# A change to a kernel

A Trainium2 kernel in raw Bass. Each change is traced through the code before it is run; then its result is given, and at the end why.

## The inputs

From the reference program:

~~~python
kernel_name = 'mk_decoder_preln_d1_seqx_r4_9d57a5'
~~~

The reference program's inputs, by name, type and shape:

~~~text
x: float32 [8, 256, 1024]
ctx_4096: float32 [8, 256, 1024]
L0_attn_Win: float32 [128, 1024]
L0_attn_bin: float32 [128]
L0_attn_ln1_w: float32 [4, 128]
L0_attn_ln1_b: float32 [4, 128]
L0_attn_phz_re: float32 [4, 128]
L0_attn_phz_im: float32 [4, 128]
L0_attn_lc_re: float32 [4, 128]
L0_attn_lc_im: float32 [4, 128]
L0_attn_sc_lin: float32 [4, 128]
L0_attn_ln2_w: float32 [4, 128]
L0_attn_ln2_b: float32 [4, 128]
L0_attn_W1: float32 [4, 512, 128]
L0_attn_b1: float32 [4, 512]
L0_attn_W2: float32 [4, 128, 512]
L0_attn_b2: float32 [4, 128]
L0_attn_lnl_w: float32 [128]
L0_attn_lnl_b: float32 [128]
L0_attn_Wout: float32 [1024, 128]
L0_attn_bout: float32 [1024]
L0_xattn_conv_w: float32 [1, 2, 7]
L0_xattn_bn_gamma: float32 [1]
L0_xattn_bn_beta: float32 [1]
L0_ffn_gate_w: float32 [1024, 8]
L0_ffn_expert_w: float32 [8, 1024, 1024]
~~~

## The kernel

This version passes the check below. Parts that the changes do not touch are left out, as marked.

~~~python
from contextlib import ExitStack
import concourse.bass as bass
from concourse import mybir
F32 = mybir.dt.float32
I32 = mybir.dt.int32
U32 = mybir.dt.uint32
BF16 = mybir.dt.bfloat16
ALU = mybir.AluOpType
ACT = mybir.ActivationFunctionType
AX = mybir.AxisListType
ds = bass.ds
P = 128
BANK = 512
EPS = 1e-5
FLT_MAX = 3.4028234663852886e38
# ... lines 16 to 19 left out
def decoder_kernel(nc, x, ctx_map, w_in, b_in, ln1_w, ln1_b, phz_re, phz_im, lc_re, lc_im, sc_lin, ln2_w, ln2_b,
                   w1, b1, w2, b2, lnl_w, lnl_b, w_out, b_out, conv_w, bn_gamma, bn_beta, gate_w, expert_w, out):
    B, S, D = x.shape
# ... lines 23 to 25 left out
    E = gate_w.shape[1]
    N = B * S
    NT = N // P
    KD = D // P
# ... lines 30 to 39 left out
    SLOTS = 2 * N // P + E - 1
    IN_FLIGHT = 3
    QP = 32
    QK = P // QP
    QD = D // QK
    NMISC = 3
    TAPS = conv_w.shape[2]
# ... lines 47 to 53 stand in the diff
            return ctx.enter_context(nc.sbuf_tensor(name, shape, dt))
        def sem(name):
            return ctx.enter_context(nc.semaphore(name))
        X = sb("X", [P, NT, D])
        Xf = X[:, :, :].rearrange("p t d -> p (t d)")
        T = sb("T", [P, KD, N])
        Tf = T[:, :, :].rearrange("p k n -> p (k n)")
        M = sb("M", [P, KD, N], mybir.dt.bfloat16)
        H = sb("H", [P, N])
        nat = sb("nat", [P, TPC, D])
        natf = nat[:, :, :].rearrange("p u d -> p (u d)")
        fin = sb("fin", [P, 2, CW])
# ... lines 66 to 72 stand in the diff
        pos_half = sb("pos_half", [P, NT])
        late = sb("late", [P, 2 * D])
        wout_t, bout_b = late[:, 0:D], late[:, D:2 * D]
        gate = sb("gate", [P, KD, E])
# ... lines 77 to 103 left out
        iota_lane = sb("iota_lane", [P, P])
        iota_slot = sb("iota_slot", [P, SLOTS])
        rev_e = sb("rev_e", [P, NT, E])
        step_t = sb("step_t", [P, E, NT])
        later_t = sb("later_t", [P, E * NT])
        tok1 = sb("tok1", [P, NT])
        spare = sb("spare", [P, 1])
        quarter = sb("quarter", [P, 1])
# ... lines 112 to 117 left out
        const_ready = sem("const_ready")
        set_pe = sem("set_pe")
# ... lines 120 to 126 stand in the diff
        io_step = io[:, 384:512].rearrange("p (e t) -> p e t", e=E)
        io_tok, io_spare, io_part = io[:, 512:528], io[:, 528:529], io[:, 529:530]
        held = sem("held")
        def hold(eng, done, n):
            eng.wait_ge(done, n)
            eng.sem_inc(held, 1)
# ... lines 133 to 138 left out
        def load_row(sp, t):
            if t >= RQ + EARLY:
                sp.wait_ge(x1_done, 2 * (t - RQ) + 2)
            sp.dma_start(X[:, t, :], x2d[t * P:(t + 1) * P, :]).then_inc(x_in[t % RQ], 16)
# ... lines 143 to 164 left out
        def ln_stats(dve, m, t):
# ... lines 166 to 168 left out
            v.bn_stats(st6[:, u, 6:12], X[:, t, BANK:D]).then_inc(ln_stat, 1)
# ... lines 170 to 285 left out
        with nc.Block() as block:
# ... lines 287 to 347 left out
            def _(pool):
# ... lines 349 to 386 left out
                def turn_out(v):
                    hold(pool, scanned, v + 1)
                    g.tensor_tensor(by_seq(b_buf, v), by_seq(b_buf, v), sin_t[:, v // CH:v // CH + 1, :].to_broadcast([P, BPC, S]), ALU.mult).then_inc(b_back, 1)
# ... lines 390 to 434 left out
                g.memset(ident[:, :], 0.0).then_inc(const_ready, 1)
                g.memset(ones[:, :], 1.0).then_inc(const_ready, 1)
                g.memset(ewide[:, :], 0.0).then_inc(const_ready, 1)
# ... lines 438 to 447 stand in the diff
                g.iota(io_lane, [[1, P]], base=0, channel_multiplier=0).then_inc(const_ready, 1)
                g.iota(io_slot, [[1, SLOTS]], base=0, channel_multiplier=0).then_inc(const_ready, 1)
                g.iota(io_rev, [[0, NT], [-1, E]], base=E, channel_multiplier=0).then_inc(const_ready, 1)
                g.iota(io_step, [[0, E], [P, NT]], base=0, channel_multiplier=0).then_inc(const_ready, 1)
                g.iota(io_tok, [[P, NT]], base=1, channel_multiplier=1).then_inc(const_ready, 1)
                g.iota(io_spare, [[0, 1]], base=N + 1, channel_multiplier=1).then_inc(const_ready, 1)
                g.iota(io_part, [[0, 1]], base=0, channel_multiplier=1).then_inc(const_ready, 1)
# ... lines 455 to 459 left out
                for dst, val in ((c_low, LOW), (c_width, HIGH - LOW), (c_one, 1.0), (c_aim, AIM_S), (c_inv, -1.0)):
                    ins = g.memset(dst, val)
                ins.then_inc(sel_pool, 1)
# ... lines 463 to 487 left out
            def _(pe):
# ... lines 489 to 540 left out
                def back(v, first, last):
                    if first == 0:
                        pe.wait_ge(w2_set, v // CH + 1)
                        if v >= 1:
                            pe.wait_ge(h_out, v)
                    for t in range(first, last):
                        pe.wait_ge(hid_act, v * FT + t + 1)
                        mm = nc.tensor.matmul(bank[OB][:, :], w2c[v // CH % 2][:, t, :], hid[:, v % 2, t, :], start=(t == 0), stop=(t == FT - 1))
                    if last == FT:
                        mm.then_inc(o_mm, 1)
                def fill(b, n):
# ... lines 552 to 599 left out
                def embed(q):
# ... lines 601 to 604 left out
                        embedded(t)
                    pe.wait_ge(e_rt, q + 1)
# ... lines 607 to 613 stand in the diff
                nc.tensor.matmul(bank[1][:, 0:NL], center[:, :], layer_par[:, :, B2], start=True, stop=True)
                nc.tensor.matmul(bank[1][:, NL:NL + 1], center[:, :], block_par[:, 0:1], start=True, stop=True).then_inc(set_pe, 1)
# ... lines 616 to 666 left out
            def _(act):
# ... lines 668 to 680 left out
                def copies(b, n):
# ... lines 682 to 684 left out
                    a.activation(tile_y(b, slice(2 * n, 2 * n + 2)), bank[TURN][:, :].rearrange("p (k s) -> p k s", k=2), ACT.Copy,
                                 scale=-1.0).then_inc(ctx_set, 1)
# ... lines 687 to 791 left out
            def _(dve):
# ... lines 793 to 906 left out
                n_link = [0]
                def link(ins):
                    n_link[0] += 1
                    ins.then_inc(set_dve, 1)
                    dve.wait_ge(set_dve, n_link[0])
                def x_stats(q):
                    for u in range(TPC):
# ... lines 914 to 916 left out
                        v_.bn_stats(st6[:, u, 6:12], x_row(t)[:, BANK:D]).then_inc(e_stat, 1)
# ... lines 918 to 928 left out
                def banded(ins):
                    n_band[0] += 1
                    ins.then_inc(tab_dve, 1)
                    dve.wait_ge(tab_dve, n_band[0])
                def taps(c):
                    if c == 0:
                        dve.wait_ge(ld_misc, NMISC * 16)
                    banded(v_.tensor_scalar(band[:, c, :], ewide[:, 0:3 * P], convw[:, c * TAPS:c * TAPS + 1], None, ALU.mult))
# ... lines 937 to 943 stand in the diff
                link(v_.tensor_copy(layer_par[:, :, B1:B1 + FT], bank[0][:, 40:56].rearrange("p (l t) -> p l t", l=NL)))
# ... lines 945 to 948 left out
                v_.bn_stats(st6[:, 0, 6:12], nat[:, 0, BANK:D]).then_inc(win_cent, 1)
# ... lines 950 to 952 left out
                v_.tensor_scalar(nat[:, 0, :], nat[:, 0, :], mv[:, 0, 0:1], None, ALU.subtract).then_inc(win_cent, 1)
# ... lines 954 to 1070 left out
            def _(sp):
                missed = sp.value_load(off_i[0:1, 0:1], min_val=0, max_val=P)
                with sp.If(missed > 0):
                    sp.sem_inc(all_tp, 1)
                    with sp.Fori(0, B) as b:
                        sp.wait_ge(all_tp, b + 1)
                        sp.dma_start(cin_all, ctx_map[ds(b, 1), :, :].rearrange("a (h p) l -> p (a h) l", p=P)).then_inc(all_in, 16)
            @block.tensor
            def _(pe):
                missed = pe.value_load(off_i[0:1, 0:1], min_val=0, max_val=P)
                with pe.If(missed > 0):
                    with pe.Fori(0, B) as b:
                        pe.wait_ge(all_in, b * 16 + 16)
                        pe.wait_ge(all_w, b * 5 + 1)
                        for k in range(KD):
                            for h in range(CT):
                                mm = nc.tensor.transpose(bank[k // 2][:, (k % 2) * S + h * P:(k % 2) * S + (h + 1) * P],
                                                         cin_all[:, h, k * P:(k + 1) * P], ident[:, :])
                        mm.then_inc(all_tp, 1)
# ... lines 1090 to 1115 left out
        KU = KD // 2
# ... lines 1117 to 1125 left out
        logits = sb("logits", [P, NT, E])
# ... lines 1127 to 1147 left out
        def in_late(*shape):
# ... lines 1149 to 1154 left out
            flat = late[:, lo - n:lo]
# ... lines 1156 to 1165 left out
        g_part = in_late(E)
        known = in_late(NT, E)
# ... lines 1168 to 1173 stand in the diff
        wslot = Tf.rearrange("p (w k n) -> p w k n", w=2, k=KD)
        out_init = sem("out_init")
        w_in_sem = [sem(f"w_in{w}") for w in range(2)]
        nrm_st = [sem(f"nrm_st{u}") for u in range(2)]
        gmul, gm_first, gm_done, back_mm, x2_done = (sem(n) for n in ("gmul", "gm_first", "gm_done", "back_mm", "x2_done"))
        l_mm, l_set, ln_nb, p1_cp, p1_tp, gs_mm = (sem(n) for n in ("l_mm", "l_set", "ln_nb", "p1_cp", "p1_tp", "gs_mm"))
        BACK, P1_BANK, P2_BANK = (0, 1, 6, 7), 2, 3
# ... lines 1181 to 1188 left out
        def wait_gated(eng, b, n):
            if b == 0:
                eng.wait_ge(gm_first, n + 1)
            else:
                eng.wait_ge(gm_done, 2 * (b - 1) + n + 1)
        with nc.Block() as block:
            @block.sync
            def _(sp):
                for t in range(EARLY, NT):
                    load_row(sp, t)
                for b in range(B):
                    for h in range(CT):
                        t = b * CT + h
# ... lines 1202 to 1209 stand in the diff
                    sp.dma_start(wslot[:, w, :, :], expert_src(w)).then_inc(w_in_sem[w], 16)
            @block.gpsimd
            def _(pool):
                for t in range(NT):
                    ln_pow(pool, 0, t)
                pool.wait_ge(g_dve, 7)
                nc.gpsimd.tensor_tensor(grs[:, :], gvar[:, :], neg_half[:, 0:2], ALU.pow).then_inc(g_pool, 1)
                for n in range(2):
                    gated_half(nc.gpsimd, 1, n, pool.wait_ge).then_inc(gm_done, 1)
                for b in range(B):
                    if b + 2 < B:
                        for n in range(2):
                            gated_half(nc.gpsimd, b + 2, n, pool.wait_ge).then_inc(gm_done, 1)
                    for h in range(CT):
                        ln_pow(pool, 1, b * CT + h)
            @block.tensor
            def _(pe):
# ... lines 1227 to 1259 left out
                nc.tensor.matmul(bank[1][:, 0:2], ones[:, :], gsum[:, :], start=True, stop=True).then_inc(g_pe, 1)
                pe.wait_ge(g_dve, 6)
                nc.tensor.matmul(bank[6][:, 0:2], ones[:, :], gsum[:, :], start=True, stop=True).then_inc(g_pe, 1)
                first_part(pe, 2, KU, KD)
                first_part(pe, 3, 0, KU)
                def back(b):
                    for n in range(2):
                        wait_gated(pe, b, n)
                        for h in range(CT):
                            if b > 0:
                                pe.wait_ge(x2_done, 4 * (b - 1) + 2 * n + h + 1)
                            for j in range(KU):
                                mm = nc.tensor.transpose(bank[BACK[2 * h + n]][:, j * P:(j + 1) * P], T[:, n * KU + j, b * S + h * P:b * S + (h + 1) * P], ident[:, :])
                            mm.then_inc(back_mm, 1)
                def first_turned(c):
                    pe.wait_ge(p1_cp, c + 1)
                    for u in range(GROUP // P):
                        t = c * (GROUP // P) + u
                        mm = nc.tensor.transpose(bank[P1_BANK][:, t * E:(t + 1) * E], by_expert[c % 2][:, u * P:(u + 1) * P], ident[0:E, 0:E])
                    mm.then_inc(p1_tp, 1)
                def second_part(b):
                    if b == 0:
                        pe.wait_ge(p1_cp, 2)
                    for h in range(CT):
                        t = CT * b + h
                        for k in range(KD):
                            mm = nc.tensor.matmul(bank[P2_BANK][:, t * E:(t + 1) * E], T[:, k, t * P:(t + 1) * P], gate[:, k, :], start=(k == 0), stop=(k == KD - 1))
                    mm.then_inc(l_mm, 1)
                back(0)
                first_part(pe, 3, KU, KD)
# ... lines 1290 to 1302 stand in the diff
                def copies(b, first, last):
                    for k in range(first, last):
                        act.wait_ge(x1_tp, (CT * b + 1) * KU + k // 2 + 1)
                        a.activation(T[:, k, b * S:(b + 1) * S], bank[TB[k // 2]][:, (k % 2) * S:(k % 2 + 1) * S], ACT.Copy,
                                     accum_out=totals[:, k, b:b + 1]).then_inc(t_set, 1)
                def sums(n):
# ... lines 1309 to 1312 left out
                    for k in range(KU):
                        ins = a.activation(junk[k], crux[n % 2][:, k, :], ACT.Copy, accum_out=pooled[:, 1, 0, h * KU + k, b:b + 1])
                    ins.then_inc(cr_sum, 1)
# ... lines 1316 to 1328 left out
                def gates_of(b):
                    if b >= 2:
                        act.sem_inc(held, 1)
                        wait_gated(act, b - 2, 1)
                        act.sem_inc(held, 1)
                    else:
                        hold(act, g_dve, 11)
                    for k in range(KD):
                        ins = a.activation(gsel[b % 2][:, k, :], M[:, k, b * S:(b + 1) * S], ACT.Identity,
                                           scale=z[:, 0, k * B + b:k * B + b + 1], bias=z[:, 1, k * B + b:k * B + b + 1])
                        if k % KU == KU - 1:
                            ins.then_inc(gmul, 1)
                def normed(t):
# ... lines 1342 to 1345 left out
                    a.activation(by_quarter[h], X[:, t, :].rearrange("p (k i a) -> p k i a", i=QK, k=KD), ACT.Identity,
                                 scale=rstd_of(1, t), bias=back_of(1, t)).then_inc(ln_out, 1)
                gates_of(0)
                gates_of(1)
                for b in range(B):
                    if b + 2 < B:
                        gates_of(b + 2)
# ... lines 1353 to 1360 stand in the diff
                def crucial(n):
                    hold(dve, t_set, (n // CT) * KD + (n % CT + 1) * KU)
# ... lines 1363 to 1365 left out
                    for k in range(KU):
                        ins = v.tensor_tensor_reduce(crux[n % 2][:, k, :], unit(T, n)[:, k, :], unit(M, n)[:, k, :], 1.0, -FLT_MAX, ALU.mult, ALU.max,
                                                     pool_at(0, n)[:, k:k + 1])
                    ins.then_inc(cr_mul, 1)
                def maxima(n):
# ... lines 1371 to 1373 left out
                    for k in range(KU):
                        ins = v.tensor_tensor_reduce(rest[:, k, :], unit(T, n)[:, k, :], crux[n % 2][:, k, :], 1.0, -FLT_MAX, ALU.subtract, ALU.max,
                                                     pool_at(1, n)[:, k:k + 1])
                    ins.then_inc(re_max, 1)
                def normed(t):
# ... lines 1379 to 1381 left out
                    v.tensor_scalar(ring[t % 2], X[:, t, :], mean_of(0, t), rstd_of(0, t), ALU.subtract, ALU.mult).then_inc(ln_out, 1)
# ... lines 1383 to 1393 left out
                dve.wait_ge(t_set, KD * B)
                dve.wait_ge(cr_sum, UNITS)
                hold(dve, re_max, UNITS)
                v.tensor_tensor(avg[1], totals, avg[0], ALU.subtract).then_inc(av_set, 1)
# ... lines 1398 to 1401 left out
                n_link = [0]
                def link(ins):
                    n_link[0] += 1
                    ins.then_inc(g_dve, 1)
                    dve.wait_ge(g_dve, n_link[0])
# ... lines 1407 to 1425 left out
                def then(ins):
                    n_then[0] += 1
                    ins.then_inc(l_set, 1)
                    dve.wait_ge(l_set, n_then[0])
                def over_e(ap):
                    return ap.unsqueeze(2).to_broadcast([P, NT, E])
# ... lines 1432 to 1455 left out
                def behind(b):
                    for h in range(CT):
                        back_shift(CT * b + h)
                for b in range(B):
# ... lines 1460 to 1466 left out
                    if b == 2:
                        dve.wait_ge(gs_mm, 1)
                        then(v.tensor_copy(g_all, bank[P1_BANK][:, NT * E:NT * E + E]))
                        dve.wait_ge(p1_tp, 4)
                        then(v.tensor_tensor(std, ve_all(0), rs_all(0), ALU.mult))
# ... lines 1472 to 1633 stand in the diff
        xgt = [Xf[:, (3 + u) * D:(4 + u) * D].rearrange("p (k n) -> p k n", k=KD) for u in range(IN_FLIGHT)]
        xg_blocks = [xg[u].rearrange("p (c k a) -> p c k a", c=QK, k=KD) for u in range(IN_FLIGHT)]
        xgt_blocks = [xgt[u].rearrange("p k (c b) -> p c k b", c=QK) for u in range(IN_FLIGHT)]
# ... lines 1637 to 1639 left out
        col_s = [sb(f"col_s{u}", [P, QK], U32) for u in range(IN_FLIGHT)]
        col_d = [sb(f"col_d{u}", [P, 1], U32) for u in range(IN_FLIGHT)]
        col_p = [sb(f"col_p{u}", [P, 1]) for u in range(IN_FLIGHT)]
# ... lines 1643 to 1654 stand in the diff
                        sp.wait_ge(tile_mm, used)
                        sp.dma_start(wslot[:, w, :, :], expert_w[ds(i * 2 + w + 2, 1), :, :].rearrange("a (k p) n -> p (a k) n", p=P)).then_inc(w_in_sem[w], 16)
                    for w in range(2):
                        sp.wait_ge(w_in_sem[w], i * 16 + 32)
                        sp.sem_inc(w_ready, 1)
            @block.gpsimd
            def _(pool):
# ... lines 1662 to 1667 left out
                def scatter(j, u, first=False):
# ... lines 1669 to 1672 left out
                    pool.sem_inc(held, 1)
                    g.indirect_dma_start(out=out[:, :], out_offset=bass.IndirectOffsetOnAxis(ap=col_d[u][:, 0:1], axis=0),
# ... lines 1675 to 1681 stand in the diff
                    gather(IN_FLIGHT + u, u)
                    scatter(u, u, first=u == 0)
# ... lines 1684 to 1697 left out
            def _(pe):
                def products(i, u):
# ... lines 1700 to 1706 left out
                    for n in range(2):
                        for k in range(KD):
                            mm = nc.tensor.matmul(bank[2 * u + n][:, :], xgt[u][:, k, :],
# ... lines 1710 to 1715 stand in the diff
                used = pe.value_load(end_i[0:1, E - 1:E], min_val=1, max_val=SLOTS + 1)
# ... lines 1717 to 1720 left out
            def _(act):
                def first_half(j, u):
                    act.wait_ge(y_mm, j + 1)
                    act.wait_ge(cols_set, j + 1)
                    nc.scalar.activation(yv[u][:, 0:BANK], bank[2 * u][:, :], ACT.Copy, scale=col_p[u][:, 0:1]).then_inc(y_act, 1)
                act.sem_inc(y_act, IN_FLIGHT)
                with act.Fori(0, ITER) as i:
                    for u in range(IN_FLIGHT):
                        first_half(i * IN_FLIGHT + u, u)
                used = act.value_load(end_i[0:1, E - 1:E], min_val=1, max_val=SLOTS + 1)
                for u, j in enumerate(LAST):
                    with act.If(used > j + 1):
                        first_half(j, u)
            @block.vector
            def _(dve):
# ... lines 1736 to 1741 left out
                def sources(j, u):
                    if not isinstance(j, int) or j >= IN_FLIGHT:
                        dve.wait_ge(xg_tp, j - IN_FLIGHT + 1)
                    v.tensor_copy(col_s[u][:, :], src_i[:, ds(j, 1), :].rearrange("p a c -> p (a c)")).then_inc(src_set, 1)
                def columns(j, u):
                    v.tensor_copy(col_d[u][:, :], dst_i[:, ds(j, 1)])
                    v.tensor_copy(col_p[u][:, :], pair_p[:, ds(j, 1)]).then_inc(cols_set, 1)
                def second_half(j, u):
                    dve.wait_ge(cols_set, j + 1)
                    dve.wait_ge(tile_mm, j + 2)
                    v.tensor_scalar(yv[u][:, BANK:D], bank[2 * u + 1][:, :], col_p[u][:, 0:1], None, ALU.mult).then_inc(y_dve, 1)
# ... lines 1753 to 1758 stand in the diff
                    sources(u + IN_FLIGHT, u)
# ... lines 1760 to 1808 left out
~~~

## The check

Each version is built for the chip and then run in the instruction-level simulator with its race detector on. The run must end, and the outputs must be finite and agree with the reference within bounds. A version can fail by a data race, a semaphore race, a deadlock, NaN or inf, wrong values, a read of memory that it has not written, or a refusal by the build. The simulator fills memory that was never written with NaN and refuses most reads of bytes that still belong to an earlier tile.

## Change 1, to the kernel above

~~~diff
--- before.py
+++ after.py
@@ -47,7 +47,7 @@
     HALF = TAPS // 2
     assert DM == P and SLOTS % IN_FLIGHT == 0 and D == 2 * BANK
     x2d = x.rearrange("b s d -> (b s) d")
-    x_nrm = nc.dram_tensor("x_nrm", [N, D], F32, kind="Internal").ap()
+    x_nrm = nc.dram_tensor("x_nrm", [N + 1, D], F32, kind="Internal").ap()
     ctx = ExitStack()
     with ctx:
         def sb(name, shape, dt=F32):
@@ -66,7 +66,7 @@
         bank = [ctx.enter_context(nc.psum_tensor(f"bank{i}", [P, BANK], F32)) for i in range(8)]
         ident = sb("ident", [P, P])
         ones = sb("ones", [P, P])
-        utri = sb("utri", [P, P])
+        upto_neg = sb("upto_neg", [P, P])
         center = sb("center", [P, P])
         inv_col = sb("inv_col", [P, 1])
         neg_half = sb("neg_half", [P, NT])
@@ -120,7 +120,6 @@
         set_act = sem("set_act")
         set_dve = sem("set_dve")
         set_pool = sem("set_pool")
-        NCONST = 9
         io = Tf[:, 0:1024].bitcast(I32)
         io_lane, io_slot = io[:, 0:P], io[:, 128:128 + SLOTS]
         io_rev = io[:, 256:384].rearrange("p (t e) -> p t e", e=E)
@@ -438,10 +437,11 @@
                 g.memset(inv_col[:, :], 1.0 / P).then_inc(const_ready, 1)
                 g.memset(neg_half[:, :], -0.5).then_inc(const_ready, 1)
                 g.memset(pos_half[:, :], 0.5).then_inc(const_ready, 1)
-                pool.wait_ge(const_ready, 6)
+                g.memset(upto_neg[:, :], 0.0).then_inc(const_ready, 1)
+                pool.wait_ge(const_ready, 7)
                 g.affine_select(out=ident[:, :], in_=ident[:, :], compare_op=ALU.not_equal, fill=1.0, base=0,
                                 pattern=[[-1, P]], channel_multiplier=1).then_inc(const_ready, 1)
-                g.affine_select(out=utri[:, :], in_=ones[:, :], compare_op=ALU.is_gt, fill=0.0, base=0,
+                g.affine_select(out=upto_neg[:, :], in_=upto_neg[:, :], compare_op=ALU.is_gt, fill=-1.0, base=0,
                                 pattern=[[1, P]], channel_multiplier=-1).then_inc(const_ready, 1)
                 g.affine_select(out=ewide[:, :], in_=ewide[:, :], compare_op=ALU.not_equal, fill=1.0, base=-(P + HALF),
                                 pattern=[[1, 3 * P + TAPS - 1]], channel_multiplier=-1).then_inc(const_ready, 1)
@@ -607,7 +607,7 @@
                     if q > 0:
                         pe.wait_ge(e_bcs, q)
                     spread(q, ZB, e_bc)
-                pe.wait_ge(const_ready, 9)
+                pe.wait_ge(const_ready, 10)
                 pe.wait_ge(ld_rows, 14 * 16)
                 nc.tensor.transpose(bank[0][:, 0:59], rows_raw[0:59, :], ident[0:59, 0:59]).then_inc(set_pe, 1)
                 pe.wait_ge(set_dve, 4)
@@ -937,7 +937,7 @@
                     for j in range(1, TAPS):
                         w_ = convw[:, c * TAPS + j:c * TAPS + j + 1]
                         banded(v_.scalar_tensor_tensor(band[:, c, :], ewide[:, j:j + 3 * P], w_, band[:, c, :], ALU.mult, ALU.add))
-                dve.wait_ge(const_ready, 16)
+                dve.wait_ge(const_ready, 17)
                 link(v_.tensor_scalar(center[:, :], ident[:, :], -1.0 / P, None, ALU.add))
                 dve.wait_ge(set_pe, 1)
                 link(v_.tensor_copy(layer_par[:, :, 0:6], bank[0][:, 0:24].rearrange("p (k l) -> p l k", k=6)))
@@ -1168,6 +1168,70 @@
         shift = in_late(NT, E)
         g_dve, g_pe, g_pool, g_act = (sem(n) for n in ("g_dve", "g_pe", "g_pool", "g_act"))
         CNT = D * B
+        Mf = M[:, :, :].rearrange("p k n -> p (k n)").bitcast(F32)
+        xo = 0
+        def small(*shape, dt=F32):
+            nonlocal xo
+            n = 1
+            for s in shape:
+                n *= s
+            xo += n
+            assert xo <= KD * N // 2
+            flat = Mf[:, xo - n:xo]
+            names = "abc"[:len(shape)]
+            return (flat if dt == F32 else flat.bitcast(dt)).rearrange(f"p ({' '.join(names)}) -> p {' '.join(names)}", **dict(zip(names, shape)))
+        best = small(2, NT)
+        hot = small(2, NT, E)
+        eq = small(NT, E)
+        first = small(NT)
+        masked = small(NT, E)
+        either = small(E, NT)
+        e2 = small(NT)
+        prob = small(2, NT)
+        prefix = small(E, NT)
+        full = small(E, NT)
+        need = small(E)
+        ends = small(E + 1)
+        begin, end = ends[:, 0:E], ends[:, 1:E + 1]
+        place = small(NT, E)
+        pos_i = small(2, NT, dt=I32)
+        lane_i = small(2, NT, dt=I32)
+        slot_i = small(2, NT, dt=I32)
+        lane = small(2, NT)
+        past = small(E, SLOTS)
+        who = small(SLOTS)
+        who_i = small(SLOTS, dt=I32)
+        odd_i = small(SLOTS, dt=I32)
+        ready_i = small(SLOTS, dt=I32)
+        end_i = small(E, dt=I32)
+        WIDE = SLOTS + SLOTS % 2
+        def small16(*shape):
+            n = 1
+            for s in shape:
+                n *= s
+            flat = small(n // 2).bitcast(BF16)
+            names = "abc"[:len(shape)]
+            return flat.rearrange(f"p ({' '.join(names)}) -> p {' '.join(names)}", **dict(zip(names, shape)))
+        lane_row = small16(P)
+        tile_base = small16(NT, WIDE)
+        sel = small16(QK, QK * QP)
+        hot_lane = [natf[:, k * N:k * N + NT * P // 2].bitcast(BF16).rearrange("p (t l) -> p t l", t=NT) for k in range(2)]
+        at_slot = [small16(NT, WIDE) for _ in range(2)]
+        of_token = [small16(NT, 2, WIDE) for _ in range(2)]
+        of_prob = [small16(NT, 3, WIDE) for _ in range(2)]
+        piece = [small16(2, NT) for _ in range(3)]
+        prob_rest = [small(2, NT) for _ in range(2)]
+        tok_parts = small16(2, WIDE)
+        tok4 = small(SLOTS)
+        pair_p = small(SLOTS)
+        unused = small(SLOTS)
+        src_i = small(SLOTS, QK, dt=U32)
+        p_set, p_mm = sem("p_set"), sem("p_mm")
+        PLACE, TOTAL, TOKEN, SOURCE, PROB = 5, 4, 0, 1, 6
+        r_sel = sem("r_sel")
+        dst_i = small(SLOTS, dt=U32)
+        dst_f = small(SLOTS)
+        r_dve, r_act, r_pe, hot_set, tok_set = (sem(n) for n in ("r_dve", "r_act", "r_pe", "hot_set", "tok_set"))
         gsel = [natf[:, u * N:(u + 1) * N].rearrange("p (k s) -> p k s", k=KD) for u in range(2)]
         nring = [H[:, u * D:(u + 1) * D] for u in range(2)]
         by_quarter = [nring[u].rearrange("p (i k a) -> p k i a", i=QK, k=KD) for u in range(2)]
@@ -1202,8 +1266,9 @@
                         sp.wait_ge(x2_done, 4 * b + 2 + h + 1)
                         sp.dma_start(out[t * P:(t + 1) * P, :], X[:, t, :]).then_inc(out_init, 16)
                         sp.wait_ge(ln_out, NT + t + 1)
-                        sp.dma_start(x_nrm[t * P:(t + 1) * P, :], nring[h]).then_inc(nrm_st[h], 16)
+                        sp.dma_start(x_nrm[1 + t * P:1 + (t + 1) * P, :], nring[h]).then_inc(nrm_st[h], 16)
                 sp.dma_start(out[N:N + P, :], X[:, 0, :]).then_inc(out_init, 16)
+                sp.dma_start(x_nrm[0:1, :], nring[0][0:1, :]).then_inc(out_init, 16)
                 sp.wait_ge(back_mm, 4 * B)
                 sp.wait_ge(l_mm, B)
                 for w in range(2):
@@ -1290,13 +1355,32 @@
                 first_turned(0)
                 first_turned(1)
                 nc.tensor.matmul(bank[P1_BANK][:, NT * E:NT * E + E], ones[:, :], g_part, start=True, stop=True).then_inc(gs_mm, 1)
-                for b in range(B):
-                    if b + 1 < B:
-                        back(b + 1)
-                    if b == 0:
-                        first_turned(2)
-                        first_turned(3)
+                back(1)
+                first_turned(2)
+                first_turned(3)
+                second_part(0)
+                second_part(1)
+                for b in range(2, B):
                     second_part(b)
+                    back(b)
+                def flat(ap):
+                    return ap.rearrange("p a b -> p (a b)")
+                pe.wait_ge(r_dve, 14)
+                nc.tensor.matmul(bank[TOTAL][:, 0:E], ones[:, :], prefix[:, :, NT - 1], start=True, stop=True).then_inc(r_pe, 1)
+                nc.tensor.matmul(bank[PLACE][:, 0:NT * E], upto_neg[:, :], flat(either), start=True, stop=False)
+                nc.tensor.matmul(bank[PLACE][:, 0:NT * E], ones[:, :], flat(prefix), start=False, stop=True).then_inc(r_pe, 1)
+                for k in range(2):
+                    pe.wait_ge(hot_set, k + 1)
+                    for t in range(NT):
+                        mm = nc.tensor.matmul(bank[TOKEN][:, 0:2 * WIDE], hot_lane[k][:, t, :], of_token[k][:, t, :, :].rearrange("p a s -> p (a s)"),
+                                              start=(k == 0 and t == 0), stop=(k == 1 and t == NT - 1))
+                mm.then_inc(r_pe, 1)
+                pe.wait_ge(r_sel, QK)
+                pe.wait_ge(tok_set, 1)
+                for c in range(QK):
+                    for j in range(2):
+                        mm = nc.tensor.matmul(bank[SOURCE][:, c * SLOTS:(c + 1) * SLOTS], sel[:, c, :], tok_parts[:, j, 0:SLOTS], start=(j == 0), stop=(j == 1))
+                mm.then_inc(r_pe, 1)
             @block.scalar
             def _(act):
                 a = nc.scalar
@@ -1353,8 +1437,14 @@
                     if b > 0:
                         for h in range(CT):
                             normed((b - 1) * CT + h)
+                for k in range(QK):
+                    a.copy(sel[:, k, :].rearrange("p (i b) -> p i b", i=QK), ident[:, k * QP:(k + 1) * QP].unsqueeze(1).to_broadcast([P, QK, QP])).then_inc(r_sel, 1)
+                a.copy(lane_row, iota_lane[:, :]).then_inc(r_sel, 1)
+                a.activation(tile_base, step_t[:, 0, :].unsqueeze(2).to_broadcast([P, NT, WIDE]), ACT.Copy, scale=float(QK)).then_inc(r_sel, 1)
                 for h in range(CT):
                     normed((B - 1) * CT + h)
+                act.wait_ge(r_dve, 13)
+                a.activation(e2[:, :], e2[:, :], ACT.Exp).then_inc(r_act, 1)
             @block.vector
             def _(dve):
                 v = nc.vector
@@ -1472,162 +1562,60 @@
                         then(v.tensor_tensor(known, bank[P1_BANK][:, 0:NT * E].rearrange("p (t e) -> p t e", e=E), over_e(std), ALU.mult))
                         then(v.tensor_tensor(shift, over_e(mean_all(0)), over_t(g_all), ALU.mult))
                         then(v.tensor_tensor(known, known, shift, ALU.add))
-                behind(B - 1)
+                dve.wait_ge(l_mm, B)
+                then(v.tensor_tensor(known, known, bank[P2_BANK][:, 0:NT * E].rearrange("p (t e) -> p t e", e=E), ALU.add))
                 then(v.tensor_tensor(shift, over_e(mean_all(1)), over_t(g_all), ALU.mult))
                 then(v.tensor_tensor(known, known, shift, ALU.subtract))
-                dve.wait_ge(l_mm, B)
-                then(v.tensor_tensor(known, known, bank[P2_BANK][:, 0:NT * E].rearrange("p (t e) -> p t e", e=E), ALU.add))
+                behind(B - 1)
                 then(v.tensor_tensor(logits[:, :, :], known, over_e(rs_all(1)), ALU.mult))
-        Mf = M[:, :, :].rearrange("p k n -> p (k n)").bitcast(F32)
-        xo = 0
-        def small(*shape, dt=F32):
-            nonlocal xo
-            n = 1
-            for s in shape:
-                n *= s
-            xo += n
-            assert xo <= KD * N // 2
-            flat = Mf[:, xo - n:xo]
-            names = "abc"[:len(shape)]
-            return (flat if dt == F32 else flat.bitcast(dt)).rearrange(f"p ({' '.join(names)}) -> p {' '.join(names)}", **dict(zip(names, shape)))
-        best = small(2, NT)
-        hot = small(2, NT, E)
-        eq = small(NT, E)
-        first = small(NT)
-        masked = small(NT, E)
-        either = small(NT, E)
-        e2 = small(NT)
-        prob = small(2, NT)
-        tot = small(E, NT)
-        upto = small(E, NT)
-        full = small(E, NT)
-        need = small(E)
-        end = small(E)
-        begin = small(E)
-        place = small(NT, E)
-        pos = small(2, NT)
-        pos_i = small(2, NT, dt=I32)
-        lane_i = small(2, NT, dt=I32)
-        lane = small(2, NT)
-        slot = small(2, NT)
-        past = small(E, SLOTS)
-        who = small(SLOTS)
-        who_i = small(SLOTS, dt=I32)
-        odd_i = small(SLOTS, dt=I32)
-        ready_i = small(SLOTS, dt=I32)
-        end_i = small(E, dt=I32)
-        hot_lane = natf[:, 0:2 * NT * P].rearrange("p (k t l) -> p k t l", k=2, t=NT)
-        hot_slot = [small(NT, 2, SLOTS) for _ in range(2)]
-        at_slot = small(NT, SLOTS)
-        tokp1 = small(SLOTS)
-        pair_p = small(SLOTS)
-        unused = small(SLOTS)
-        tok_f = small(SLOTS)
-        src_i = small(SLOTS, QK, dt=U32)
-        sel = small(QK, QK, QP)
-        r_sel = sem("r_sel")
-        dst_i = small(SLOTS, dt=U32)
-        dst_f = small(SLOTS)
-        r_dve, r_act, r_pe, hot_set, tok_set = (sem(n) for n in ("r_dve", "r_act", "r_pe", "hot_set", "tok_set"))
-        with nc.Block() as block:
-            @block.scalar
-            def _(act):
-                for k in range(QK):
-                    nc.scalar.copy(sel[:, :, k, :], ident[:, :].rearrange("p (g b) -> p g b", g=QK)).then_inc(r_sel, 1)
-                act.wait_ge(r_dve, 13)
-                nc.scalar.activation(e2[:, :], e2[:, :], ACT.Exp).then_inc(r_act, 1)
-            @block.tensor
-            def _(pe):
-                pe.wait_ge(r_dve, 12)
-                nc.tensor.matmul(bank[0][:, 0:NT * E], utri[:, :], either[:, :, :].rearrange("p t e -> p (t e)"), start=True, stop=True)
-                nc.tensor.matmul(bank[1][:, 0:NT * E], ones[:, :], either[:, :, :].rearrange("p t e -> p (t e)"), start=True, stop=True).then_inc(r_pe, 1)
+                n_route = [0]
+                def route(ins):
+                    n_route[0] += 1
+                    ins.then_inc(r_dve, 1)
+                    dve.wait_ge(r_dve, n_route[0])
+                route(v.tensor_reduce(best[:, 0, :], logits[:, :, :], AX.X, ALU.max))
+                route(v.tensor_tensor(eq[:, :, :], logits[:, :, :], over_e(best[:, 0, :]), ALU.is_equal))
+                route(v.tensor_tensor(eq[:, :, :], eq[:, :, :], rev_e[:, :, :], ALU.mult))
+                route(v.tensor_reduce(first[:, :], eq[:, :, :], AX.X, ALU.max))
+                route(v.tensor_tensor(hot[:, 0, :, :], eq[:, :, :], over_e(first[:, :]), ALU.is_equal))
+                route(v.scalar_tensor_tensor(masked[:, :, :], hot[:, 0, :, :], -FLT_MAX, logits[:, :, :], ALU.mult, ALU.add))
+                route(v.tensor_reduce(best[:, 1, :], masked[:, :, :], AX.X, ALU.max))
+                route(v.tensor_tensor(eq[:, :, :], masked[:, :, :], over_e(best[:, 1, :]), ALU.is_equal))
+                route(v.tensor_tensor(eq[:, :, :], eq[:, :, :], rev_e[:, :, :], ALU.mult))
+                route(v.tensor_reduce(first[:, :], eq[:, :, :], AX.X, ALU.max))
+                route(v.tensor_tensor(hot[:, 1, :, :], eq[:, :, :], over_e(first[:, :]), ALU.is_equal))
+                v.tensor_tensor(e2[:, :], best[:, 1, :], best[:, 0, :], ALU.subtract)
+                route(v.tensor_tensor(either.rearrange("p e t -> p t e"), hot[:, 0, :, :], hot[:, 1, :, :], ALU.add))
+                v.memset(begin[:, 0:1], 0.0).then_inc(r_dve, 1)
+                n_route[0] += 1
+                route(v.tensor_tensor_scan(prefix.rearrange("p e t -> p (e t)"), later_t[:, :], either.rearrange("p e t -> p (e t)"), 0.0, ALU.mult, ALU.add))
+                assert n_route[0] == 14
+                dve.wait_ge(r_pe, 1)
+                route(v.tensor_tensor(full[:, :, :], step_t[:, :, :], bank[TOTAL][:, 0:E].unsqueeze(2).to_broadcast([P, E, NT]), ALU.is_lt))
+                route(v.tensor_reduce(need[:, :], full[:, :, :], AX.X, ALU.add))
+                route(v.tensor_tensor_scan(end, ones[:, 0:E], need[:, :], 0.0, ALU.mult, ALU.add))
+                dve.wait_ge(r_pe, 2)
+                route(v.scalar_tensor_tensor(place[:, :, :], begin.unsqueeze(1).to_broadcast([P, NT, E]), float(P),
+                                             bank[PLACE][:, 0:NT * E].rearrange("p (e t) -> p t e", e=E), ALU.mult, ALU.add))
+                route(v.tensor_tensor(hot[:, :, :, :], hot[:, :, :, :], place[:, :, :].unsqueeze(1).to_broadcast([P, 2, NT, E]), ALU.mult))
+                route(v.tensor_reduce(pos_i[:, :, :], hot[:, :, :, :], AX.X, ALU.add))
+                v.tensor_scalar(lane_i[:, :, :], pos_i[:, :, :], P - 1, None, ALU.bitwise_and)
+                route(v.tensor_scalar(slot_i[:, :, :], pos_i[:, :, :], 7, None, ALU.logical_shift_right))
+                dve.wait_ge(r_sel, QK + 2)
+                v.tensor_copy(lane[:, :, :], lane_i[:, :, :])
                 for k in range(2):
-                    pe.wait_ge(hot_set, k + 1)
+                    route(v.tensor_tensor(at_slot[k][:, :, 0:SLOTS], iota_slot[:, :].unsqueeze(1).to_broadcast([P, NT, SLOTS]),
+                                          slot_i[:, k, :].unsqueeze(2).to_broadcast([P, NT, SLOTS]), ALU.is_equal))
+                    v.tensor_scalar(of_token[k][:, :, 0, 0:SLOTS], at_slot[k][:, :, 0:SLOTS], tok1[:, 0:1], float(QK), ALU.mult, ALU.mult)
+                    v.tensor_tensor(of_token[k][:, :, 1, 0:SLOTS], at_slot[k][:, :, 0:SLOTS], tile_base[:, :, 0:SLOTS], ALU.mult)
                     for t in range(NT):
-                        mm = nc.tensor.matmul(bank[2][:, 0:2 * SLOTS], hot_lane[:, k, t, :], hot_slot[k][:, t, :, :].rearrange("p a s -> p (a s)"),
-                                              start=(k == 0 and t == 0), stop=(k == 1 and t == NT - 1))
-                mm.then_inc(r_pe, 1)
-                pe.wait_ge(r_sel, QK)
-                pe.wait_ge(tok_set, 1)
-                for c in range(QK):
-                    mm = nc.tensor.matmul(bank[3][:, c * SLOTS:(c + 1) * SLOTS], sel[:, c, :, :].rearrange("p i b -> p (i b)"), tok_f[:, :],
-                                          start=True, stop=True)
-                mm.then_inc(r_pe, 1)
-            @block.vector
-            def _(dve):
-                v = nc.vector
-                n_link = [0]
-                def link(ins):
-                    n_link[0] += 1
-                    ins.then_inc(r_dve, 1)
-                    dve.wait_ge(r_dve, n_link[0])
-                def over_e(ap):
-                    return ap.unsqueeze(2).to_broadcast([P, NT, E])
-                link(v.tensor_reduce(best[:, 0, :], logits[:, :, :], AX.X, ALU.max))
-                link(v.tensor_tensor(eq[:, :, :], logits[:, :, :], over_e(best[:, 0, :]), ALU.is_equal))
-                link(v.tensor_tensor(eq[:, :, :], eq[:, :, :], rev_e[:, :, :], ALU.mult))
-                link(v.tensor_reduce(first[:, :], eq[:, :, :], AX.X, ALU.max))
-                link(v.tensor_tensor(hot[:, 0, :, :], eq[:, :, :], over_e(first[:, :]), ALU.is_equal))
-                link(v.scalar_tensor_tensor(masked[:, :, :], hot[:, 0, :, :], -FLT_MAX, logits[:, :, :], ALU.mult, ALU.add))
-                link(v.tensor_reduce(best[:, 1, :], masked[:, :, :], AX.X, ALU.max))
-                link(v.tensor_tensor(eq[:, :, :], masked[:, :, :], over_e(best[:, 1, :]), ALU.is_equal))
-                link(v.tensor_tensor(eq[:, :, :], eq[:, :, :], rev_e[:, :, :], ALU.mult))
-                link(v.tensor_reduce(first[:, :], eq[:, :, :], AX.X, ALU.max))
-                link(v.tensor_tensor(hot[:, 1, :, :], eq[:, :, :], over_e(first[:, :]), ALU.is_equal))
-                link(v.tensor_tensor(either[:, :, :], hot[:, 0, :, :], hot[:, 1, :, :], ALU.add))
-                assert n_link[0] == 12
-                link(v.tensor_tensor(e2[:, :], best[:, 1, :], best[:, 0, :], ALU.subtract))
-                dve.wait_ge(r_act, 1)
-                link(v.tensor_scalar(prob[:, 0, :], e2[:, :], 1.0, None, ALU.add))
-                link(v.reciprocal(prob[:, 0, :], prob[:, 0, :]))
-                link(v.tensor_tensor(prob[:, 1, :], e2[:, :], prob[:, 0, :], ALU.mult))
-                dve.wait_ge(r_pe, 1)
-                link(v.tensor_copy(tot[:, :, :], bank[1][:, 0:NT * E].rearrange("p (t e) -> p e t", e=E)))
-                link(v.tensor_tensor_scan(upto[:, :, :].rearrange("p e t -> p (e t)"), later_t[:, :], tot[:, :, :].rearrange("p e t -> p (e t)"),
-                                          0.0, ALU.mult, ALU.add))
-                link(v.tensor_tensor(full[:, :, :], step_t[:, :, :], upto[:, :, NT - 1:NT].to_broadcast([P, E, NT]), ALU.is_lt))
-                link(v.tensor_reduce(need[:, :], full[:, :, :], AX.X, ALU.add))
-                link(v.tensor_tensor_scan(end[:, :], ones[:, 0:E], need[:, :], 0.0, ALU.mult, ALU.add))
-                link(v.tensor_tensor(begin[:, :], end[:, :], need[:, :], ALU.subtract))
-                link(v.tensor_tensor(upto[:, :, :], upto[:, :, :], tot[:, :, :], ALU.subtract))
-                link(v.scalar_tensor_tensor(upto[:, :, :], begin[:, :].unsqueeze(2).to_broadcast([P, E, NT]), float(P), upto[:, :, :], ALU.mult, ALU.add))
-                link(v.tensor_tensor(place[:, :, :], bank[0][:, 0:NT * E].rearrange("p (t e) -> p t e", e=E),
-                                     upto[:, :, :].rearrange("p e t -> p t e"), ALU.add))
-                for k in range(2):
-                    link(v.tensor_tensor(eq[:, :, :], hot[:, k, :, :], place[:, :, :], ALU.mult))
-                    link(v.tensor_reduce(pos[:, k, :], eq[:, :, :], AX.X, ALU.add))
-                link(v.tensor_copy(pos_i[:, :, :], pos[:, :, :]))
-                link(v.tensor_scalar(lane_i[:, :, :], pos_i[:, :, :], P - 1, None, ALU.bitwise_and))
-                link(v.tensor_copy(lane[:, :, :], lane_i[:, :, :]))
-                link(v.tensor_scalar(pos_i[:, :, :], pos_i[:, :, :], 7, None, ALU.logical_shift_right))
-                link(v.tensor_copy(slot[:, :, :], pos_i[:, :, :]))
-                link(v.tensor_tensor(past[:, :, :], iota_slot[:, :].unsqueeze(1).to_broadcast([P, E, SLOTS]),
-                                     end[:, :].unsqueeze(2).to_broadcast([P, E, SLOTS]), ALU.is_ge))
-                link(v.tensor_reduce(who[:, :], past[:, :, :].rearrange("p e s -> p s e"), AX.X, ALU.add))
-                link(v.tensor_scalar(who[:, :], who[:, :], float(E - 1), None, ALU.min))
-                link(v.tensor_copy(who_i[:, :], who[:, :]))
-                link(v.tensor_scalar(odd_i[:, :], who_i[:, :], 1, None, ALU.bitwise_and))
-                link(v.tensor_scalar(ready_i[:, :], who[:, :], 1.0, None, ALU.add))
-                link(v.tensor_scalar(end_i[:, :], end[:, :], 1.0, None, ALU.add))
-                for k in range(2):
-                    v.tensor_tensor(hot_lane[:, k, :, :], iota_lane[:, :].unsqueeze(1).to_broadcast([P, NT, P]),
-                                    lane[:, k, :].unsqueeze(2).to_broadcast([P, NT, P]), ALU.is_equal)
-                    link(v.tensor_tensor(at_slot[:, :, :], iota_slot[:, :].unsqueeze(1).to_broadcast([P, NT, SLOTS]),
-                                         slot[:, k, :].unsqueeze(2).to_broadcast([P, NT, SLOTS]), ALU.is_equal))
-                    v.tensor_tensor(hot_slot[k][:, :, 0, :], at_slot[:, :, :], tok1[:, :].unsqueeze(2).to_broadcast([P, NT, SLOTS]), ALU.mult)
-                    link(v.tensor_tensor(hot_slot[k][:, :, 1, :], at_slot[:, :, :], prob[:, k, :].unsqueeze(2).to_broadcast([P, NT, SLOTS]), ALU.mult))
-                    dve.sem_inc(hot_set, 1)
-                dve.wait_ge(r_pe, 2)
-                link(v.tensor_copy(tokp1[:, :], bank[2][:, 0:SLOTS]))
-                link(v.tensor_copy(pair_p[:, :], bank[2][:, SLOTS:2 * SLOTS]))
-                link(v.tensor_scalar(unused[:, :], tokp1[:, :], 0.0, spare[:, 0:1], ALU.is_equal, ALU.mult))
-                link(v.tensor_scalar(tok_f[:, :], tokp1[:, :], -1.0, 0.0, ALU.add, ALU.max))
-                dve.sem_inc(tok_set, 1)
-                link(v.tensor_tensor(dst_f[:, :], tokp1[:, :], unused[:, :], ALU.add))
-                link(v.tensor_scalar(dst_i[:, :], dst_f[:, :], -1.0, None, ALU.add))
+                        ins = v.tensor_scalar(hot_lane[k][:, t, :], lane_row, lane[:, k, t:t + 1], None, ALU.is_equal)
+                    ins.then_inc(hot_set, 1)
                 dve.wait_ge(r_pe, 3)
-                link(v.tensor_scalar(src_i[:, :, :].rearrange("p s c -> p c s"), bank[3][:, 0:QK * SLOTS].rearrange("p (c s) -> p c s", c=QK),
-                                     float(QK), quarter[:, 0:1], ALU.mult, ALU.add))
+                v.tensor_copy(tok_parts[:, :, 0:SLOTS], bank[TOKEN][:, 0:2 * WIDE].rearrange("p (j s) -> p j s", j=2)[:, :, 0:SLOTS]).then_inc(tok_set, 1)
+                dve.wait_ge(r_pe, 4)
+                route(v.tensor_scalar(src_i[:, :, :].rearrange("p s c -> p c s"), bank[SOURCE][:, 0:QK * SLOTS].rearrange("p (c s) -> p c s", c=QK),
+                                      quarter[:, 0:1], None, ALU.add))
         ITER = SLOTS // IN_FLIGHT - 1
         LAST = range(ITER * IN_FLIGHT, SLOTS)
         xg = [Xf[:, u * D:(u + 1) * D] for u in range(IN_FLIGHT)]
@@ -1643,12 +1631,14 @@
         xg_in = [sem(f"xg_in{u}") for u in range(IN_FLIGHT)]
         src_set, cols_set, xg_tp, y_mm, y_act, y_dve, y_out, w_ready, tile_mm = (sem(n) for n in (
             "src_set", "cols_set", "xg_tp", "y_mm", "y_act", "y_dve", "y_out", "w_ready", "tile_mm"))
+        r_fin = sem("r_fin")
         with nc.Block() as block:
             @block.sync
             def _(sp):
                 for w in range(2):
                     sp.wait_ge(w_in_sem[w], 16)
                     sp.sem_inc(w_ready, 1)
+                sp.wait_ge(cols_set, IN_FLIGHT)
                 with sp.Fori(0, E // 2 - 1) as i:
                     for w in range(2):
                         used = sp.value_load(end_i[0:1, ds(i * 2 + w, 1)], min_val=1, max_val=SLOTS + 1)
@@ -1675,7 +1665,7 @@
                                          in_=yv[u], in_offset=None, compute_op=ALU.add).then_inc(y_out, 16)
                 for u in range(2):
                     pool.wait_ge(nrm_st[u], B * 16)
-                pool.wait_ge(out_init, NT * 16 + 16)
+                pool.wait_ge(out_init, NT * 16 + 32)
                 for u in range(IN_FLIGHT):
                     gather(u, u)
                 for u in range(IN_FLIGHT):
@@ -1710,6 +1700,12 @@
                                                   Tf[:, ds(odd * (KD * D) + (k * D + n * BANK), BANK)], start=(k == 0), stop=(k == KD - 1))
                         mm.then_inc(y_mm if n == 0 else tile_mm, 1)
                 pe.sem_inc(tile_mm, 1)
+                for k in range(2):
+                    pe.wait_ge(p_set, k + 1)
+                    for t in range(NT):
+                        mm = nc.tensor.matmul(bank[PROB][:, 0:3 * WIDE], hot_lane[k][:, t, :], of_prob[k][:, t, :, :].rearrange("p a s -> p (a s)"),
+                                              start=(k == 0 and t == 0), stop=(k == 1 and t == NT - 1))
+                mm.then_inc(p_mm, 1)
                 with pe.Fori(0, ITER) as i:
                     for u in range(IN_FLIGHT):
                         products(i, u)
@@ -1753,6 +1749,40 @@
                 dve.sem_inc(y_dve, IN_FLIGHT)
                 for u in range(IN_FLIGHT):
                     sources(u, u)
+                n_weigh = [0]
+                def weigh(ins):
+                    n_weigh[0] += 1
+                    ins.then_inc(r_fin, 1)
+                    dve.wait_ge(r_fin, n_weigh[0])
+                v.tensor_scalar(end_i[:, :], end, 1.0, None, ALU.add)
+                dve.wait_ge(r_act, 1)
+                weigh(v.tensor_scalar(prob[:, 0, :], e2[:, :], 1.0, None, ALU.add))
+                weigh(v.reciprocal(prob[:, 0, :], prob[:, 0, :]))
+                weigh(v.tensor_tensor(prob[:, 1, :], e2[:, :], prob[:, 0, :], ALU.mult))
+                weigh(v.tensor_copy(piece[0], prob[:, :, :]))
+                weigh(v.tensor_tensor(prob_rest[0], prob[:, :, :], piece[0], ALU.subtract))
+                weigh(v.tensor_copy(piece[1], prob_rest[0]))
+                weigh(v.tensor_tensor(prob_rest[1], prob_rest[0], piece[1], ALU.subtract))
+                weigh(v.tensor_copy(piece[2], prob_rest[1]))
+                weigh(v.tensor_tensor(past[:, :, :], iota_slot[:, :].unsqueeze(1).to_broadcast([P, E, SLOTS]),
+                                      end.unsqueeze(2).to_broadcast([P, E, SLOTS]), ALU.is_ge))
+                weigh(v.tensor_reduce(who[:, :], past[:, :, :].rearrange("p e s -> p s e"), AX.X, ALU.add))
+                weigh(v.tensor_scalar(who[:, :], who[:, :], float(E - 1), None, ALU.min))
+                v.tensor_scalar(ready_i[:, :], who[:, :], 1.0, None, ALU.add)
+                weigh(v.tensor_copy(who_i[:, :], who[:, :]))
+                weigh(v.tensor_scalar(odd_i[:, :], who_i[:, :], 1, None, ALU.bitwise_and))
+                for k in range(2):
+                    for j in range(3):
+                        ins = v.tensor_tensor(of_prob[k][:, :, j, 0:SLOTS], at_slot[k][:, :, 0:SLOTS], piece[j][:, k, :].unsqueeze(2).to_broadcast([P, NT, SLOTS]), ALU.mult)
+                    ins.then_inc(p_set, 1)
+                token = bank[TOKEN][:, 0:2 * WIDE].rearrange("p (j s) -> p j s", j=2)
+                weigh(v.tensor_reduce(tok4[:, :], token[:, :, 0:SLOTS].rearrange("p j s -> p s j"), AX.X, ALU.add))
+                weigh(v.tensor_scalar(unused[:, :], tok4[:, :], 0.0, spare[:, 0:1], ALU.is_equal, ALU.mult))
+                weigh(v.scalar_tensor_tensor(dst_f[:, :], tok4[:, :], 1.0 / QK, unused[:, :], ALU.mult, ALU.add))
+                v.tensor_scalar(dst_i[:, :], dst_f[:, :], -1.0, None, ALU.add)
+                dve.wait_ge(p_mm, 1)
+                weigh(v.tensor_reduce(pair_p[:, :], bank[PROB][:, 0:3 * WIDE].rearrange("p (j s) -> p j s", j=3)[:, :, 0:SLOTS].rearrange("p j s -> p s j"), AX.X, ALU.add))
+                for u in range(IN_FLIGHT):
                     columns(u, u)
                 for u in range(LEAD):
                     turned(u, 0, u)
~~~

### Trace

1. The diff, hunk by hunk.
- `x_nrm` gets N+1 rows.
- `utri` becomes `upto_neg`.
- `NCONST` goes. One memset is added, and the `const_ready` waits move 6→7, 9→10 and 16→17.
- The `small` overlay on M moves ahead of the third block. It adds bf16 tiles, `p_set`, `p_mm`, and banks 5, 4, 0, 1, 6. `hot_lane` becomes bf16 on `natf`.
- SP stores `x_nrm` one row lower and adds a row-0 store on `out_init`.
- PE reorders `back`, `first_turned` and `second_part`, then adds the TOTAL, PLACE, TOKEN and SOURCE matmuls.
- ACT adds the `sel`, `lane_row`, `tile_base` and `Exp` work.
- DVE swaps the `behind(B - 1)` and `known` steps and takes in routing on `r_dve`. The routing block goes.
- Fourth block: SP waits `cols_set`, Pool waits `out_init` +32, PE adds PROB matmuls, DVE adds the `weigh` chain.

2. Sizes. `io_tok` spans 16 columns, so NT=16 and N=2048. `io_rev` holds 128, so E=8. D=1024 and KD=8. Two k blocks of S fill a bank, so S=256, CT=2, B=8. SLOTS=39 and WIDE=40.

3. Constants. Six memsets, then `upto_neg` as the seventh, and `wait_ge(const_ready, 7)`. Three selects reach 10 and seven iotas reach 17. The printed waits agree. Any `const_ready` wait in left-out lines cannot be judged.

4. Is the place arithmetic right? `upto_neg[q,m]` stays 0 where m−q>0 and is −1 otherwise. PLACE therefore holds the inclusive prefix total up to t minus the sum over q≥m. That equals the exclusive prefix over t plus the sum over q<m, the old value. `begin` is `ends` shifted by one with a zero first, which matches `end - need`. Both PLACE matmuls cover the same 128 columns, with start only on the first. Correct.

5. Are the bf16 values exact? 4·(p+1) is at most 512 with p+1≤128, and 512·t has t≤15; both fit 8 significant bits. `lane_row` reaches 127. The three probability pieces rebuild fp32. A slot and lane takes one token, so the PSUM sums add no rounding. Source is 4·tok1 + quarter into a table moved down one row; an unused slot reads row 0, which is stored. `out_init` receives 16·16+16+16, the new wait.

6. Padding: the TOKEN matmul reads 80 columns, and columns 39 and 79 are not written as `of_token`. Those bytes are M's, and `crucial` and `gates_of` read M over all units, so they were written. The results land in PSUM columns that `0:SLOTS` drops. Closed.

7. `r_dve` count: eleven routes to `hot[:, 1]`, `either` 12, memset 13, scan 14. The assert holds, ACT's 13 covers `e2`, and PE's 14 covers `prefix`. `r_sel` gets 4+1+1=6, which is `QK + 2`. `r_pe` runs TOTAL 1, PLACE 2, TOKEN 3, SOURCE 4, in the order DVE waits.

8. The overlay sum is about 6,700 words against 8,192. DVE begins writing it after `l_mm` ≥ 8 and after x2 of every batch, which follows the gating that used `gsel`. ACT's own writes come after its last `gates_of`, and its `ln_nb` waits in `normed` for batch 6 cover those reads, since DVE posts `ln_nb` for batch 6 after `residual(7)`, which needs batch 7 gated.

9. PE order. Before, `back(b + 1)` always ran ahead of `second_part(b + 1)`. Now:
`back(1)`, `first_turned(2)`, `first_turned(3)`, `second_part(0)`, `second_part(1)`, then
`for b in range(2, B): second_part(b); back(b)`.
`second_part(b)` reads `T[:, k, t * P:(t + 1) * P]` for all k. Its only wait is `if b == 0: pe.wait_ge(p1_cp, 2)`. `back(b)` opens each half with `wait_gated(pe, b, n)` and then transposes the same T columns. So T is what the gating writes, and `wait_gated` is its fence; the body of `gated_half` is left out, but a gated result placed elsewhere would leave `back` transposing ungated T.

10. Could some earlier PE wait cover b=2? `wait_gated(eng, 2, n)` asks for `gm_done` ≥ 3 and 4. Before `second_part(2)`, PE has passed `back(1)`: `gm_done` ≥ 1, 2, and `x2_done` ≥ 1 to 4. `first_turned` waits `p1_cp` ≥ 3 and 4, which belong to the first, ungated part. Pool posts `gm_done` 1 and 2 for batch 1, then runs `gated_half(nc.gpsimd, 2, n, ...)` for 3 and 4. Batch 2 gating comes after `gm_done` 1 and 2, and none of the events PE has seen needs it done. `x2_done` 4 concerns batch 0 only, and DVE needs nothing of batch 2 for it.

11. Middle trip, b=4. PE has passed `back(3)`: `gm_done` ≥ 6 and `x2_done` ≥ 12−4+4=12, which is all of batch 2. The fence for batch 4 is 7 and 8. Pool does `gated_half` for batch 4 at its b=2, next after `gm_done` 6 except for batch 1's `ln_pow`. No wait joins the two. Last trip, b=7: PE has `gm_done` ≥ 12 and needs 13 and 14. The gap is the same on every trip. For b=0 and b=1 `back` comes first, so those are fenced.

12. Does it deadlock as well? `back(b)` waits for Pool gating and x2 of b−1, and neither depends on `second_part(b)`; only `l_mm` does, and it is needed at b=B. It runs on. PE and Pool are separate engines, and the Trainium skill's overview says unsynced concurrent access to one memory is a real hazard. Queue order on either side does not join them.

13. Fourth block, briefly. DVE reads TOKEN in bank 0 while PE writes PROB in bank 6; products on bank 0 need `xgt`, which DVE's `turned` appears to write after that read, though the wait line is left out. `odd_i` and `ready_i` precede `p_set`, which PE waits for. SP's `cols_set` wait precedes its `end_i` loads, and DVE does not need SP's weight loads to reach `columns`. No fault there in the printed lines.

14. Weighing. The constants, place arithmetic, counts and padding hold. The unfenced access is PE's read of T for batches 2 to 7 against Pool's in-place gating. It has no ordering on any schedule, so a race detector meets it in the third block before any output is compared. Wrong logits would follow only if the read really lands early. The forecast is a data race on T.

Verdict before the run: it fails with a data race (chance of passing: 7 in 100).

### Result

The version was refused by the build.

~~~text
ValueError: Not accumulating in float32! This might be a precision bug. Fix or silence `with nc.allow_low_precision(reason=...):`
  line 1836, in kernel: decoder_kernel(nc, *args, res)
  line 1448, in decoder_kernel: @block.vector
  line 1601, in _: route(v.tensor_reduce(pos_i[:, :, :], hot[:, :, :, :], AX.X, ALU.add))
~~~

## Trying a fix

The build stops at `tensor_reduce(pos_i[:, :, :], hot[:, :, :, :], AX.X, ALU.add)`: this sum writes straight into `pos_i`, declared `small(2, NT, dt=I32)`. Before the change, each reduction wrote the float32 tile `pos`, and a `tensor_copy` converted it to `pos_i`. Dropping `pos` and that copy set off the refusal. The repair must supply a float32 sum and a separate conversion before the integer mask and shift; silencing the message would only step round it. The other printed add reductions, into `need`, `who`, `tok4` and `pair_p`, write float32. The refusal came before any simulation, so it clears nothing in steps 9 to 11. From batch 2 on, `second_part(b)` still reads T ahead of `wait_gated`, likely during in-place gating. Waiting on both halves there keeps the new order.

~~~diff
--- before.py
+++ after.py
@@ -1195,4 +1195,5 @@
         begin, end = ends[:, 0:E], ends[:, 1:E + 1]
         place = small(NT, E)
+        pos = small(2, NT)
         pos_i = small(2, NT, dt=I32)
         lane_i = small(2, NT, dt=I32)
@@ -1362,4 +1363,6 @@
                 second_part(1)
                 for b in range(2, B):
+                    for n in range(2):
+                        wait_gated(pe, b, n)
                     second_part(b)
                     back(b)
@@ -1599,5 +1602,6 @@
                                              bank[PLACE][:, 0:NT * E].rearrange("p (e t) -> p t e", e=E), ALU.mult, ALU.add))
                 route(v.tensor_tensor(hot[:, :, :, :], hot[:, :, :, :], place[:, :, :].unsqueeze(1).to_broadcast([P, 2, NT, E]), ALU.mult))
-                route(v.tensor_reduce(pos_i[:, :, :], hot[:, :, :, :], AX.X, ALU.add))
+                route(v.tensor_reduce(pos[:, :, :], hot[:, :, :, :], AX.X, ALU.add))
+                route(v.tensor_copy(pos_i[:, :, :], pos[:, :, :]))
                 v.tensor_scalar(lane_i[:, :, :], pos_i[:, :, :], P - 1, None, ALU.bitwise_and)
                 route(v.tensor_scalar(slot_i[:, :, :], pos_i[:, :, :], 7, None, ALU.logical_shift_right))
~~~

The sum now lands in float32 and an exact copy makes the integers. `pos` adds 32 words to about 6,724, under 8,192. The extra `r_dve` step comes after 14, the last count another engine is printed waiting for. The T waits are ones `back(b)` makes anyway, so they should add no deadlock. A left-out line that reads the shifted `x_nrm`, or a second build refusal or a race among the new bf16 tiles, remains the main risk. Chance of passing: 77 in 100.

The patched version passed the check.

The run confirms that the build accepts the patched version and that it passes the check; it was not run on a chip. The patch cures the refused reduce and gives up the change's direct integer output. A float32 tile was not the only repair, as the text before the patch has it: the message also offers `nc.allow_low_precision`, and for a sum of exact whole numbers that would have dropped only a warning that does not apply here. The PE waits give up any overlap of `second_part(b)` with batch b's gating. No run tested them alone, and their need rests on the left-out body of `gated_half`. No other printed place needs mending.

## Why change 1 failed

The rule that decides comes from the message: the build refuses an adding reduce whose output is not float32, unless the code allows it with `nc.allow_low_precision`. It does so while tracing the instruction, so no values, waits or schedule matter. What protected these lines before was the float32 tile between the sum and the conversion.

The integer sum itself would have lost nothing. After the multiply, `hot` holds at most one nonzero value among the E=8 summed, a whole place below SLOTS·P = 39·128 = 4992. The Trainium skill gives the Vector engine an fp32 datapath, exact for integers below 2^24.

On a chip. The build refuses this version, so no program exists and nothing reaches a chip.

The trace in hindsight. No step visited the `tensor_reduce` into `pos_i`. Step 4 stopped at `place`, step 5 tested exactness for the bf16 tiles, the probability pieces and the source rows, and step 7 counted routes without looking at their output dtypes. The removed float32 `pos` beside the new I32 output showed the fault, given the builder's check on accumulation.

Step 14 ranked a race first, but a build refusal comes before any run.

The second fault, in steps 9 to 11, is likely real: for b from 2 on, `second_part(b)` reads T before `back(b)` reaches `wait_gated`. No run tested it. The patched version does not have that gap, since PE waits for both halves before `second_part(b)`. The counts in those steps recount correctly (3 and 4 for b=2, 13 and 14 for b=7).

To carry over. When a change gives an adding reduce another output dtype, as by fusing a later conversion into it, check that dtype against the builder's float32-accumulation rule before tracing any semaphore. Exact whole numbers do not exempt it by themselves; they are a sound reason for the explicit `nc.allow_low_precision`.
